# A change to a kernel

A Trainium2 kernel in raw Bass. Each change is traced through the code before it is run; then its result is given, and at the end why.

## The inputs

From the reference program:

~~~python
kernel_name = 'mk_early_fusion_d2_tok_img256_r4_f450c7'
~~~

The reference program's inputs, by name, type and shape:

~~~text
x: float32 [8, 64, 128, 64]
txt: float32 [8, 32, 64]
L0_tok_W: float32 [64, 1152]
L0_attn_w_qkv: float32 [64, 192]
L0_attn_b_qkv: float32 [192]
L0_attn_w_out: float32 [64, 64]
L0_attn_b_out: float32 [64]
L0_ffn_gate_w: float32 [64, 16]
L0_ffn_gate_b: float32 [16]
L0_ffn_w1: float32 [16, 64, 128]
L0_ffn_b1: float32 [16, 128]
L0_ffn_w2: float32 [16, 128, 64]
L0_ffn_b2: float32 [16, 64]
L0_ffn_gamma: float32 [64]
L0_ffn_beta: float32 [64]
L1_attn_E: float32 [64, 256]
L1_attn_Dx: float32 [256, 64]
L1_attn_Dy: float32 [256, 64]
L1_ffn_Wg: float32 [8, 64]
L1_ffn_bg: float32 [8]
L1_ffn_W1: float32 [8, 256, 64]
L1_ffn_b1: float32 [8, 256]
L1_ffn_W2: float32 [8, 64, 256]
L1_ffn_b2: float32 [8, 64]
~~~

## The kernel

This version passes the check below. Parts that the changes do not touch are left out, as marked.

~~~python
from contextlib import ExitStack
import numpy as np
import concourse.bass as bass
from concourse import mybir
from concourse.alu_op_type import AluOpType as ALU
F32 = mybir.dt.float32
BF16 = mybir.dt.bfloat16
U32 = mybir.dt.uint32
ACT = mybir.ActivationFunctionType
AX = mybir.AxisListType
P = 128
B, C, T, V, D = 8, 64, 128, 64, 64
STRIDE, PATCH = 8, 16
WIN = T // STRIDE
TXT = 32
TOK = V * WIN
SEQ = TOK + TXT
NT = -(-SEQ // P)
FULL = SEQ // P
CH = SEQ // 3
NC = SEQ // CH
HEADS, DH = 8, 8
QUAD = 4
HG = HEADS // QUAD
PARTS = 3
# ... lines 26 to 28 left out
KMAX = KS + PARTS
# ... lines 30 to 58 left out
class Program:
    def __init__(self, nc, ctx, arg, const, out):
        self.nc, self.ctx, self.arg, self.const, self.out = nc, ctx, arg, const, out
        self.hid = ctx.enter_context(nc.sbuf_tensor("hid", [P, B, NT, D], F32))
        self.eye = ctx.enter_context(nc.sbuf_tensor("eye", [P, P], F32))
        self.eye_bf = ctx.enter_context(nc.sbuf_tensor("eye_bf", [P, P], BF16))
        self.eps = ctx.enter_context(nc.sbuf_tensor("eps", [P, NT], F32))
        self.minus_half = ctx.enter_context(nc.sbuf_tensor("minus_half", [P, NT], F32))
        self.qk_scr = nc.dram_tensor("qk_scr", (B, 2, HEADS, PARTS, DH, SEQ), BF16, kind="Internal").ap()
        self.inv_scr = nc.dram_tensor("inv_scr", (B, HEADS, SEQ), F32, kind="Internal").ap()
        self.sum_scr = nc.dram_tensor("sum_scr", (B, HG, P, SEQ), F32, kind="Internal").ap()
        self.max_scr = nc.dram_tensor("max_scr", (B * HG, PARTS, QUAD * FULL + 1, P), BF16, kind="Internal").ap()
        self.sems, self.sem_ctx = [], ExitStack()
    def sem(self, name):
        self.sems.append(self.sem_ctx.enter_context(self.nc.semaphore(name)))
        return self.sems[-1]
    def software_dma_sem(self, name):
        return self.ctx.enter_context(self.nc.semaphore(name))
# ... lines 77 to 82 left out
def load_quad(g, sp, half_in, b, p, q, keys):
    heads = slice(p * QUAD, p * QUAD + QUAD)
    r = 64 * p
    for k, (qa, _) in enumerate(PAIRS):
        sp.dma_start(q[r + k * DH:r + k * DH + DH, :, :], g.qk_scr[b, 0, heads, qa, :, :].rearrange("h d t -> d h t")).then_inc(half_in[b % 2][p], 16)
    for lo, n in SHARE:
        sp.dma_start(keys[r + lo * DH:r + (lo + n) * DH, :, :],
                     g.qk_scr[b, 1, heads, 0:n, :, :].rearrange("h a d t -> (a d) h t")).then_inc(half_in[b % 2][p], 16)
def set_ones(do, keys, ones_set):
    for p in range(HG):
        rows = keys[64 * p + 32:64 * p + 64, :, :].rearrange("p h t -> p (h t)").bitcast(U32)
        do.memset(rows, 0x3F803F80).then_inc(ones_set, 1)
def tokens_project_stage(g, v_all, first):
    nc, arg, hid = g.nc, g.arg, g.hid
    x, W = arg["x"], arg["L0_tok_W"]
    NB = B // 2
    PIECES = 4
    TP = T // PIECES
    NR = 2 * (PATCH // 2 + 1)
    OJ, OI = 4, D // 4
    QH = FULL // 2
    consts_in, w_in, txt_in, bias_in = g.sem("consts_in"), g.sem("w_in"), g.software_dma_sem("txt_in"), g.sem("bias_in")
    w_folded, w_kept = g.sem("w_folded"), g.sem("w_kept")
    mixed, mix_kept, swung, swing_kept = g.sem("mixed"), g.sem("mix_kept"), g.sem("swung"), g.sem("swing_kept")
    x_in = [g.sem(f"x_in{s}") for s in range(2)]
    padded, projected, evacuated = g.sem("padded"), g.sem("projected"), g.sem("evacuated")
# ... lines 109 to 115 stand in the diff
    t_turned, t_xT, t_qk, t_v, t_kept, t_part, t_rest, t_sent = (
        g.sem("t_" + n) for n in ("turned", "xT", "qk", "v", "kept", "part", "rest", "sent"))
    with ExitStack() as c:
        sb = lambda n, s, d=F32: c.enter_context(nc.sbuf_tensor(n, s, d))
        ps = lambda n, s: c.enter_context(nc.psum_tensor(n, s, F32))
        dft = sb("dft", [P, 32])
        w_raw, w_mix = sb("w_raw", [P, OI, C]), sb("w_mix", [P, OI, 2, C])
        w_fold = sb("w_fold", [P, PATCH, OJ, OI])
        less_last, wq_raw, wq = sb("a_less_last", [P, P]), sb("a_wq_raw", [P, 3 * D]), sb("a_wq", [P, 3 * D])
        xt = [sb(f"xt{s}", [P, T + STRIDE, V]) for s in range(2)]
        tokT = sb("tokT", [P, 2, 512])
# ... lines 127 to 133 stand in the diff
        txT = sb("t_xT", [P, NB * TXT])
        tq_part = [sb(f"t_qk_part{i}", [P, B, TXT], BF16) for i in range(PARTS)]
        tq_rest = sb("t_qk_rest", [P, B, TXT])
        p_a, p_b = ps("a_p_a", [P, 4, 512]), ps("a_p_b", [P, 4, 512])
        p_tok, p_turn, p_x = p_a[:, 0:2, :], p_a[:, 2, :], p_a[:, 3, :]
        p_qk, p_v = p_b[:, 0:2, :], p_b[:, 2:4, :]
        block = c.enter_context(nc.Block())
        row_half = lambda e: slice(e * D, e * D + D)
        by_half = lambda v: v.rearrange("p (r i) d -> p r i d", r=2)
        @block.sync
        def _(sp):
            def load(m):
                for k in range(PIECES):
                    sp.dma_start(xt[m % 2][:, k * TP:k * TP + TP, :].rearrange("p t v -> p (t v)"),
                                 x[2 * m:2 * m + 2, :, k * TP:k * TP + TP, :].rearrange("b c t v -> (b c) (t v)")).then_inc(x_in[m % 2], 16)
# ... lines 149 to 155 stand in the diff
            sp.wait_ge(consts_in, 48)
            load(0)
            sp.wait_ge(w_kept, 1)
            for e in range(2):
                sp.dma_start(wq[e * D + D - 1:e * D + D, :], arg["L0_attn_b_qkv"].rearrange("(a n) -> a n", a=1)).then_inc(bias_in, 16)
            load(1)
            for m in range(1, NB + 1):
                if m == 1:
                    for i in range(PARTS):
                        sp.wait_ge(t_part, i + 1)
                        for b in range(B):
                            sp.dma_start(g.qk_scr[b, :, :, i, :, TOK:SEQ].rearrange("a h d t -> (a h) d t"), tq_part[i][:, b, :]).then_inc(t_sent, 16)
                if m + 1 < NB:
                    sp.wait_ge(projected, m)
                    load(m + 1)
                send(2 * m - 2)
                send(2 * m - 1)
                if 2 <= m <= 3:
                    if m == 2:
                        sp.wait_ge(ones_set[0], 2)
                        sp.wait_ge(t_sent, 16 * PARTS * B)
# ... lines 177 to 184 stand in the diff
            pool.dma_start(hid[0:TXT, :, FULL, :], arg["txt"].rearrange("b t d -> t b d")).then_inc(txt_in, 16)
            nc.gpsimd.memset(xn[:, :, :, :, D - 1:D], 1.0).then_inc(set_up, 1)
            nc.gpsimd.memset(txn[:, :, :, D - 1:D], 1.0).then_inc(set_up, 1)
            nc.gpsimd.memset(v_all[:, :, 0:FULL, :, DH:DH + 1], 1.0).then_inc(set_up, 1)
            nc.gpsimd.memset(v_all[:, :, FULL, :, :], 0.0).then_inc(set_up, 1)
            for h in range(HEADS):
                r = 32 * (h % QUAD)
                pool.wait_ge(set_up, 4 + h)
                nc.gpsimd.memset(v_all[r:r + 32, :, FULL, h, DH:DH + 1], 1.0).then_inc(set_up, 1)
            def pad(m):
                pool.wait_ge(x_in[m % 2], 16 * PIECES * (m // 2 + 1))
                nc.gpsimd.tensor_copy(xt[m % 2][:, T:T + STRIDE, :], xt[m % 2][:, T - 1:T, :].to_broadcast([P, STRIDE, V])).then_inc(padded, 1)
            def scale(b):
                e = b % 2
                pool.wait_ge(moments, FULL * (b + 1))
                nc.gpsimd.tensor_tensor(rs[:, e, 1, :], mv[:, e, :, 1], g.eps[:, 0:FULL], ALU.add).then_inc(rstd, 1)
                pool.wait_ge(rstd, 2 * b + 1)
                nc.gpsimd.tensor_tensor(rs[:, e, 0, :], rs[:, e, 1, :], g.minus_half[:, 0:FULL], ALU.pow).then_inc(rstd, 1)
# ... lines 203 to 208 left out
            set_ones(nc.gpsimd, k_first, ones_set[0])
            pool.wait_ge(ones_set[0], 2)
# ... lines 211 to 217 left out
        def _(pe):
# ... lines 219 to 266 left out
            def qk(b):
                pe.wait_ge(xT_ready, b + 1)
                pe.wait_ge(rest, b) if b else pe.wait_ge(t_rest, 1)
                for r in range(2):
                    last = nc.tensor.matmul(p_qk[:, r, :], wq[row_half(r), 0:2 * D], xT[row_half(r), b % 2, :], start=True, stop=True)
                last.then_inc(qk_done, 1)
            def values(b):
                pe.wait_ge(v_kept, b) if b else pe.wait_ge(t_kept, 2 * QUAD)
# ... lines 275 to 284 left out
            def text_products():
                pe.wait_ge(t_xT, 1)
                pe.wait_ge(bias_in, 32)
                for e in range(2):
                    last = nc.tensor.matmul(p_qk[:, e, 0:NB * TXT], wq[row_half(e), 0:2 * D], txT[row_half(e), :], start=True, stop=True)
                last.then_inc(t_qk, 1)
                for i in range(NB):
                    for q in range(QUAD):
# ... lines 293 to 324 left out
        def _(act):
            for j in range(OJ):
                act.dma_start(w_raw[32 * j:32 * j + NR, :, :], W[OI * j:OI * j + OI, :].rearrange("o (r c) -> r o c", c=C)).then_inc(w_in, 16)
            act.dma_start(less_last[:], g.const["less_last"]).then_inc(consts_in, 16)
            for e in range(2):
                act.dma_start(wq_raw[e * D:e * D + D, :], arg["L0_attn_w_qkv"]).then_inc(w_in, 16)
            def evacuate(b):
                act.wait_ge(projected, b // 2 + 1)
                if b >= 2:
                    act.wait_ge(turned, b - 1)
                nc.scalar.copy(tokT[:, b % 2, :].rearrange("p (v n) -> p v n", n=WIN),
                               p_tok[:, b % 2, :].rearrange("p (n v) -> p v n", n=WIN)).then_inc(evacuated, 1)
            def store(b):
                act.wait_ge(turned, b + 1)
                nc.scalar.copy(hid[:, b, 0:FULL, :].rearrange("p (h q) d -> p q h d", h=2),
                               p_turn.rearrange("p (q h d) -> p q h d", q=4, h=2)).then_inc(stored, 1)
            def untangle(b):
                act.wait_ge(xn_turned, b + 1)
                if b >= 2:
                    act.wait_ge(v_done, b - 1)
# ... lines 345 to 353 stand in the diff
                    act.wait_ge(set_up, 4 + HEADS)
                nc.scalar.copy(v_all[:, b, 0:FULL, :, 0:DH].rearrange("p (r i) h d -> p r (i h) d", r=2),
# ... lines 356 to 364 stand in the diff
            for q in range(2):
                nc.scalar.copy(w_mix[:, q * OJ:q * OJ + OJ, :, :].rearrange("p i e c -> p (i e c)"), p_a[:, q, :]).then_inc(mix_kept, 1)
            act.wait_ge(swung, 1)
            for q in range(2):
                nc.scalar.copy(w_fold[:, :, :, q * OJ:q * OJ + OJ].rearrange("p k j i -> p i j k"),
                               p_b[:, q, :].rearrange("p (i j k) -> p i j k", i=4, j=4)[:, :, :, 0:PATCH]).then_inc(swing_kept, 1)
            act.wait_ge(t_turned, 1)
            nc.scalar.copy(txT[:, :], p_x[:, 0:NB * TXT]).then_inc(t_xT, 1)
            act.wait_ge(t_qk, 1)
            nc.scalar.copy(tq_part[0][:, :, :].rearrange("p (i e) n -> p e i n", e=2),
                           p_qk[:, :, 0:NB * TXT].rearrange("p e (i n) -> p e i n", n=TXT)).then_inc(t_part, 1)
            act.wait_ge(t_rest, 1)
            nc.scalar.copy(tq_part[1][:, :, :], tq_rest[:, :, :]).then_inc(t_part, 1)
            for m in range(1, NB + 1):
                b = 2 * m - 2
                evacuate(b)
                evacuate(b + 1)
                store(b)
# ... lines 383 to 389 left out
        def _(dve):
# ... lines 391 to 401 left out
            nc.vector.tensor_tensor(tcen[:, :, :], hid[0:TXT, :, FULL, :], tmv[:, :, 0:1].to_broadcast([TXT, B, D]), ALU.subtract).then_inc(t_centred, 1)
# ... lines 403 to 417 left out
            nc.vector.tensor_tensor(tq_rest[:, :, :].rearrange("p (i e) n -> p e i n", e=2), p_qk[:, :, 0:NB * TXT].rearrange("p e (i n) -> p e i n", n=TXT),
                                    tq_part[0][:, :, :].rearrange("p (i e) n -> p e i n", e=2), ALU.subtract).then_inc(t_rest, 1)
            dve.wait_ge(t_v, 1)
            for q in range(QUAD):
                r = slice(32 * q, 32 * q + 32)
                for e in range(2):
                    nc.vector.tensor_copy(v_all[r, :, FULL, :, 0:DH].rearrange("p (i e) (a q) d -> p e q i a d", e=2, q=QUAD)[:, e, q, :, :, :],
                                          p_v[r, e, 0:NB * D].rearrange("p (i a q d) -> p q i a d", i=NB, q=QUAD, d=DH)[:, q, :, :, :]).then_inc(t_kept, 1)
            dve.wait_ge(t_part, 2)
            nc.vector.tensor_tensor(tq_part[2][:, :, :], tq_rest[:, :, :], tq_part[1][:, :, :], ALU.subtract).then_inc(t_part, 1)
# ... lines 428 to 432 left out
                for t in range(FULL):
                    nc.vector.bn_stats(st[:, b % 2, t, :], hid[:, b, t, :]).then_inc(stats, 1)
            def gather(b):
                dve.wait_ge(stats, FULL * (b + 1))
                for t in range(FULL):
                    nc.vector.bn_aggr(mv[:, b % 2, t, :], st[:, b % 2, t, :]).then_inc(moments, 1)
            def centre(b):
                dve.wait_ge(moments, FULL * (b + 1))
                nc.vector.tensor_tensor(cen[:, b % 2, :, :], hid[:, b, 0:FULL, :], wide(mv[:, b % 2, :, 0], D), ALU.subtract).then_inc(centred, 1)
            def normalise(b):
                dve.wait_ge(rstd, 2 * b + 2)
                dve.wait_ge(centred, b + 1)
                if b >= 2:
                    dve.wait_ge(xn_turned, b - 1)
                nc.vector.tensor_tensor(xn[:, b % 2, :, :, 0:D - 1].rearrange("p i r d -> p r i d"), by_half(cen[:, b % 2, :, 0:D - 1]),
                                        by_half(wide(rs[:, b % 2, 0, :], D - 1)), ALU.mult).then_inc(normed, 1)
            def subtract_first(b):
# ... lines 450 to 462 stand in the diff
                gather(b)
                centre(b)
                measure(b + 1)
                normalise(b)
                gather(b + 1)
                centre(b + 1)
                normalise(b + 1)
                for e in range(2):
                    subtract_first(b + e)
                    third_part(b + e)
def wait_alone(engine, sem, value, alone):
    engine.wait_ge(sem, value)
    engine.sem_inc(alone, 1)
def layernorm_stats(nc, dve, n, src, st, mv, sems):
    stats_done, moments_done, rstd_done, alone = sems
    for t in range(NT):
        nc.vector.bn_stats(st[:, t, :], src(t)).then_inc(stats_done, 1)
# ... lines 480 to 482 left out
def layernorm_apply(nc, dve, n, src, dst, mv, sems, rows_done, twice=False):
    dve.wait_ge(sems[2], 2 * n + 2)
    for t in range(NT):
        rows = src(t) if not twice else src(t).unsqueeze(1).to_broadcast([P, 2, D])
        nc.vector.tensor_scalar(dst(t), rows, mv[:, t, 0:1], mv[:, t, 2:3], ALU.subtract, ALU.mult)\
# ... lines 488 to 498 left out
def attend_stage(g, v_all, own, steps, late_ctx, first):
    nc = g.nc
    NQ = B * HG
    QN = SEQ - TOK
    WIDE = 512
    PR_RING, S_RING = 12, 3
    FULL_ROWS = QUAD * FULL
    ROWS = FULL_ROWS + 1
    UNITS = [(a, jt, q) for a in range(2) for jt in range(NT) for q in range(QUAD if jt < FULL else 1)] + [(2, 0, 0), (2, 4, 0), (2, FULL, 0)]
# ... lines 508 to 511 left out
    MS = FULL_ROWS + 3
    half_in, ones_set = first["half_in"], first["ones_set"]
# ... lines 514 to 522 left out
    keep = lambda n, s: late_ctx.enter_context(nc.sbuf_tensor(n, s, F32))
# ... lines 524 to 554 left out
    def project(pe, b, out, out_text):
        r = slice(b % 2 * D, b % 2 * D + D)
        pe.wait_ge(w_in, 48)
        pe.wait_ge(att_ready, b + 1)
        for t in range(FULL):
            nc.tensor.matmul(out[:, t * D:t * D + D], attT[r, t * P:t * P + P], w_out[r, :], start=True, stop=True)
        return nc.tensor.matmul(out_text[0:TXT, 0:D], attT[r, TOK:SEQ], w_out[r, :], start=True, stop=True)
    def add_rows(dve, b, out, out_text):
        dve.wait_ge(biased, B + 1)
        nc.vector.tensor_tensor(g.hid[:, b, 0:FULL, :].rearrange("p t d -> p (t d)"), g.hid[:, b, 0:FULL, :].rearrange("p t d -> p (t d)"),
                                out, ALU.add).then_inc(joined, 1)
        nc.vector.tensor_tensor(g.hid[0:TXT, b, FULL, :], g.hid[0:TXT, b, FULL, :], out_text[0:TXT, 0:D], ALU.add).then_inc(joined, 1)
        dve.wait_ge(joined, 2 * b + 2)
    own["late"] = (load_sums, spread_inverse, invert, divide, project, add_rows)
    with ExitStack() as c:
        sb = lambda n, s, d=F32: c.enter_context(nc.sbuf_tensor(n, s, d))
        ps = lambda n, s: c.enter_context(nc.psum_tensor(n, s, F32))
        q_st = [first["q"], sb("b_q1", [P, QUAD, SEQ], BF16)]
# ... lines 573 to 579 stand in the diff
        max_row = sb("b_max_row", [ROWS, PARTS, P], BF16)
        bias = sb("c_bias", [P, D])
        p_m = ps("b_p_m", [P, 2, 2, 512])
        p_s = ps("b_p_s", [P, S_RING, 512])
        p_o = ps("b_p_o", [P, 512])
        own["fold"] = (p_m[:, 0, 0, :], p_m[:, 0, 1, :], p_m[:, 1, 0, :])
        own["p_g"], own["p_l"] = p_m[:, 1, 1, :], p_m[:, 1, 0, :]
        sync_steps, pool_steps, tensor_steps, scalar_steps, vector_steps = steps
        block = c.enter_context(nc.Block())
        TURN, JOIN = MS, MS + 1
        TEXT_KEYS, TEXT_ROWS, TEXT_END = FULL_ROWS, FULL_ROWS + 1, FULL_ROWS + 2
        HEAD = 7
        GROUPS = [u for u in range(US) if UNITS[u][0] < 2 and UNITS[u][1] < FULL and UNITS[u][2] == 0]
        TEXT = [u for u in range(US) if UNITS[u][0] < 2 and UNITS[u][1] == FULL]
        TAIL = [u for u in range(US) if UNITS[u][0] == 2]
        BLOCK_END = [u for u in LAST if u + 1 not in TEXT and u not in TAIL[:-1]]
        SLOTS, alone, paired, turn_sums_at = [], {}, {}, {}
        def slot(j, x):
# ... lines 598 to 608 left out
        for x in range(FULL_ROWS + 3):
# ... lines 610 to 614 left out
        for j in range(NQ):
# ... lines 616 to 618 left out
            for n, u in enumerate(GROUPS):
# ... lines 620 to 624 left out
                for at in range(0, 2 if n in (12, 14) else 4, 2):
                    paired_at(U + at, j + 1 + y // FULL_ROWS, y % FULL_ROWS)
# ... lines 627 to 634 left out
            for u in TAIL[:-1]:
                by_itself_at(US * j + u, j + 1 + y // FULL_ROWS, y % FULL_ROWS)
                y += 1
        slot_of = {step: X for X, step in enumerate(SLOTS)}
# ... lines 639 to 644 left out
        def load_head(sp, j):
            b, p = divmod(j, HG)
            h, r = p * QUAD, 64 * (1 - p)
            if j >= 2 * HG:
                sp.wait_ge(rows_free, slot_of[j - HG, HEAD - 1] + 1)
            for a, (lo, n) in enumerate(SHARE):
                sp.dma_start(q_head[r + lo * DH:r + (lo + PARTS - a) * DH, :],
                             g.qk_scr[b, 0, h, a, :, :].unsqueeze(0).to_broadcast([PARTS - a, DH, SEQ])).then_inc(head_in[p], 16)
                sp.dma_start(k_head[r + lo * DH:r + (lo + n) * DH, :],
                             g.qk_scr[b, 1, h, 0:n, :, :].rearrange("a d t -> (a d) t")).then_inc(head_in[p], 16)
        def send_max(sp, j):
            b, p = divmod(j, HG)
            s, r = b % 2, 64 * p + KS
            sp.wait_ge(max_copied, j + 1)
            sp.dma_start(g.max_scr[j, :, :, :].rearrange("a r i -> r a i"), max_row[:, :, :]).then_inc(max_sent, 16)
            sp.wait_ge(max_sent, 16 * (j + 1))
            for a in range(PARTS):
                sp.dma_start(q_st[s][r + a:r + a + 1, :, 0:TOK],
                             g.max_scr[j, a:a + 1, 0:FULL_ROWS, :].rearrange("a (h t) i -> a h (t i)", t=FULL)).then_inc(max_in[p], 16)
            sp.dma_start(q_st[s][r:r + PARTS, :, TOK:SEQ],
                         g.max_scr[j, :, FULL_ROWS, :].rearrange("a (q i) -> a q i", q=QUAD)).then_inc(max_in[p], 16)
# ... lines 666 to 671 stand in the diff
            for e in range(2):
                sp.dma_start(w_out[e * D:e * D + D, :], g.arg["L0_attn_w_out"]).then_inc(w_in, 16)
            sp.dma_start(bias[:, :], g.arg["L0_attn_b_out"].rearrange("(a d) -> a d", a=1).to_broadcast([P, D])).then_inc(w_in, 16)
            load_experts, load_biases, spread_out, spread_in, _ = sync_steps(sp)
            load_head(sp, HG)
            send_max(sp, 0)
            for j in range(NQ):
                b, p = divmod(j, HG)
                if j + 1 < NQ:
                    send_max(sp, j + 1)
                joins = p == HG - 1 and b + 1 < B
                if joins:
                    load_sums(sp, b)
                if b + 2 < B:
                    sp.wait_ge(pv_done, US * (j + 1))
                    load_quad(g, sp, half_in, b + 2, p, q_st[b % 2], k_st[b % 2])
                if j + HG + 1 < NQ:
                    load_head(sp, j + HG + 1)
                if joins:
                    spread_inverse(sp, b)
                if j == NQ - 3:
                    load_experts()
                if j == NQ - 1:
                    load_biases()
                    spread_out(0)
# ... lines 697 to 702 stand in the diff
                nc.gpsimd.tensor_tensor(g.hid[:, b, 0:FULL, :], g.hid[:, b, 0:FULL, :], bias[:, :].unsqueeze(1).to_broadcast([P, FULL, D]), ALU.add)\
                    .then_inc(biased, 1)
            nc.gpsimd.tensor_tensor(g.hid[0:TXT, :, FULL, :], g.hid[0:TXT, :, FULL, :], bias[0:TXT, :].unsqueeze(1).to_broadcast([TXT, B, D]), ALU.add)\
                .then_inc(biased, 1)
            clear_biases, set_ones_column, rstd_of, _ = pool_steps(pool)
            clear_biases()
            set_ones_column(pool)
            for n in range(NQ * SUMS):
                j, a = divmod(n, SUMS)
                b, p = divmod(j, HG)
                w = WIDE if a < 2 else QN
                if n == NQ * SUMS - SUMS - 2:
                    rstd_of(0)
                    rstd_of(1)
                pool.wait_ge(sum_copied, n + 1)
                pool.dma_start(g.sum_scr[b, p, :, a * WIDE:a * WIDE + w], sums[:, n % 2, 0:w]).then_inc(sum_sent[n % 2], 16)
                if j % HG == 0 and j and a == 0:
                    divide(pool, b - 1)
        @block.scalar
        def _(act):
            def copy_sums(n):
# ... lines 724 to 728 left out
                nc.scalar.copy(sums[:, n % 2, 0:w], p_o[:, 0:w]).then_inc(sum_copied, 1)
            _, _, _, soften, _, _ = scalar_steps(act, nc.scalar.copy)
# ... lines 731 to 747 left out
        def _(dve):
            def rows_there(X):
                if X in pair_of:
                    dve.wait_ge(scored, pair_of[X] + 1)
                else:
                    dve.wait_ge(rows_full, by_itself.index(X) + 1)
            def row_max(j, x):
                X = slot_of[j, x]
                rows_there(X)
                s = X % 2
                if x < FULL_ROWS:
                    nc.vector.tensor_reduce(m3[:, x, 0:1], p_m[:, s, :, :].rearrange("p k n -> p (k n)"), axis=AX.X, op=ALU.max).then_inc(rows_free, 1)
                elif x == FULL_ROWS:
                    nc.vector.tensor_reduce(m3[:, 0:FULL_ROWS, 1], p_m[:, s, :, :].rearrange("p k (r n) -> p (k r) n", n=QN), axis=AX.X, op=ALU.max)\
                        .then_inc(rows_free, 1)
                elif x == FULL_ROWS + 1:
                    nc.vector.tensor_reduce(m3[:, FULL_ROWS, 0:1], p_m[:, s, :, :].rearrange("p k n -> p (k n)"), axis=AX.X, op=ALU.max).then_inc(rows_free, 1)
                else:
                    nc.vector.tensor_reduce(m3[:, FULL_ROWS, 1:2], p_m[:, s, 0, 0:QN], axis=AX.X, op=ALU.max).then_inc(rows_free, 1)
            def max_parts(j):
                dve.wait_ge(rows_free, max(slot_of[j, x] for x in range(MS)) + 1)
                nc.vector.tensor_reduce(neg_max[:, :], m3[:, :, :], axis=AX.X, op=ALU.max, negate=True).then_inc(max_step, 1)
# ... lines 770 to 772 left out
                nc.vector.tensor_tensor(max_rest[:, :], neg_max[:, :], max_part[:, 0, :], ALU.subtract).then_inc(max_step, 1)
# ... lines 774 to 776 left out
                nc.vector.tensor_tensor(max_part[:, 2, :], max_rest[:, :], max_part[:, 1, :], ALU.subtract).then_inc(max_step, 2)
            def turned(j):
                X = slot_of[j, TURN]
                rows_there(X)
                if j >= 1:
                    dve.wait_ge(max_sent, 16 * j)
                nc.vector.tensor_copy(max_row[:, :, :].rearrange("r a i -> r (a i)"),
                                      p_m[0:ROWS, X % 2, 0, :].bitcast(BF16)[:, 0:PARTS * P]).then_inc(max_copied, 1)
# ... lines 785 to 787 left out
            def join(b):
                X = slot_of[b, JOIN]
                rows_there(X)
                add_rows(dve, b, p_m[:, X % 2, 0, :], p_m[:, X % 2, 1, :])
                dve.sem_inc(rows_free, 1)
            keep_weights, double, untangle, _, keep_gates, _ = scalar_steps(dve, nc.vector.tensor_copy)
            measure, gather, normalise, rank, choose, _ = vector_steps(dve)
            def gate_first_batch():
                dve.wait_ge(joined, 2 * (B - 1))
                measure(0)
                gather(0)
                normalise(0)
                double(0)
                measure(1)
                gather(1)
                normalise(1)
                keep_weights()
                for k in range(3):
                    untangle(0, k)
                double(1)
                rank(0, 0)
                rank(0, 1)
                choose(0, 0)
                choose(0, 1)
# ... lines 812 to 817 stand in the diff
                    join(j)
                elif x == TURN:
                    turned(j)
                else:
                    row_max(j, x)
                    left[j] -= 1
                    if left[j] == 0:
                        max_parts(j)
            gate_first_batch()
        @block.tensor
        def _(pe):
            def rows_ready(j, x):
                X = slot_of[j, x]
                if x == 0 and from_copy(j, x):
                    pe.wait_ge(head_in[j % HG], HEAD_IN * (j // HG))
                if x == (HEAD if j >= HG else 0):
                    pe.wait_ge(half_in[j // HG % 2][j % HG], HALF_IN * (j // HG // 2 + 1))
                if x == TURN:
                    pe.wait_ge(max_step, 6 * j + 6)
                if X >= 2:
                    pe.wait_ge(rows_free, X - 1)
# ... lines 839 to 852 left out
            def rows(j, x):
# ... lines 854 to 860 left out
                elif x < FULL_ROWS:
                    for k in range(2):
                        last = piece(j, x, k)
                elif x == TEXT_KEYS:
                    for y in range(FULL_ROWS):
                        i, t = divmod(y, FULL)
                        bank, at = divmod(y * QN, 512)
                        last = nc.tensor.matmul(out[:, bank, at:at + QN], q_st[s][r, i, t * P:t * P + P], k_st[s][r, i, TOK:SEQ],
                                                start=True, stop=True)
                elif x < TURN:
                    for bank, lo, w in [(0, 0, WIDE), (1, WIDE, WIDE)] if x == TEXT_ROWS else [(0, TOK, QN)]:
                        for i in range(QUAD):
                            last = nc.tensor.matmul(out[32 * i:32 * i + 32, bank, 0:w], q_st[s][r, i, TOK:SEQ], k_st[s][r, i, lo:lo + w],
                                                    start=True, stop=True)
                else:
                    for a in range(PARTS):
                        last = nc.tensor.transpose(out[0:ROWS, 0, :].bitcast(BF16)[:, a * P:a * P + P], max_part[:, a, :], g.eye_bf[:])
# ... lines 878 to 881 left out
            def score(j, u):
# ... lines 883 to 892 left out
                elif a < 2:
                    for i in range(QUAD):
                        last = nc.tensor.matmul(out[32 * i:32 * i + 32, :], k_st[s][r, i, TOK:SEQ], q_st[s][r, i, a * WIDE:a * WIDE + WIDE],
                                                start=True, stop=True)
                elif jt < FULL:
                    for t in range(4):
                        for i in range(QUAD):
                            last = nc.tensor.matmul(out[:, (t * QUAD + i) * QN:(t * QUAD + i) * QN + QN], k_st[s][r, i, (jt + t) * P:(jt + t) * P + P],
                                                    q_st[s][r, i, TOK:SEQ], start=True, stop=True)
                else:
                    for i in range(QUAD):
                        last = nc.tensor.matmul(out[32 * i:32 * i + 32, 0:QN], k_st[s][r, i, TOK:SEQ], q_st[s][r, i, TOK:SEQ], start=True, stop=True)
                last.then_inc(scored, 1)
            def weigh(j, lo, hi):
# ... lines 907 to 913 left out
                if a < 2:
                    for i in range(QUAD):
                        slot = (US * j + (lo + i if jt < FULL else lo)) % PR_RING
                        last = nc.tensor.matmul(p_o[32 * i:32 * i + DH + 1, :], v[:, jt, p * QUAD + i, :], prob[:, slot, :],
                                                start=(jt == 0), stop=(jt == FULL), skip_group_check=True)
                else:
                    slot = (US * j + lo) % PR_RING
                    for t in range(4 if jt < FULL else 1):
                        for i in range(QUAD):
                            at = (t * QUAD + i) * QN if jt < FULL else 0
                            last = nc.tensor.matmul(p_o[32 * i:32 * i + DH + 1, 0:QN], v[:, jt + t, p * QUAD + i, :], prob[:, slot, at:at + QN],
# ... lines 925 to 964 left out
def moe_phase(g, c, pre, E, H, w1_arg, b1_arg, w2_arg, b2_arg, gate_w, gate_b, keep, acc, send, feed, place):
# ... lines 966 to 984 left out
    gated, hidden_done, relu_done, summed, sum_copied, sent = (
        g.sem(pre + n) for n in ("gated", "hidden", "relu", "summed", "sum_copied", "sent"))
    c_scr = nc.dram_tensor(pre + "c_scr", (B, E, SEQ), F32, kind="Internal").ap()
    FIRST_GROUP = [0] + [max(0, (b - 1) * GB - 4) for b in range(1, B)]
    BIAS_GROUP = [5] + [first + 10 for first in FIRST_GROUP[1:]]
# ... lines 990 to 1016 left out
    sb = lambda n, s, d=F32: place[n] if n in place else c.enter_context(nc.sbuf_tensor(pre + n, s, d))
# ... lines 1018 to 1041 left out
    def sync_steps(sp):
# ... lines 1043 to 1061 left out
        def spread_out(b):
            sp.wait_ge(kept, 2 * b + 2)
            sp.dma_start(c_scr[b, :, 0:TOK].rearrange("e (t p) -> t e p", p=P), cT[:, :]).then_inc(c_sent, 16)
            sp.dma_start(c_scr[b, :, TOK:SEQ], cT_text[:, :]).then_inc(c_sent, 16)
# ... lines 1066 to 1075 left out
        def send_out(b):
            sp.wait_ge(misc_free, out_use(b, 1) + 1)
            sp.dma_start(g.out[b, 0:TOK, :].rearrange("(t p) d -> p t d", p=P), acc[b][:, 0:FULL, :]).then_inc(sent, 16)
            sp.dma_start(g.out[b, TOK:SEQ, :], acc[b][0:TXT, FULL, :]).then_inc(sent, 16)
        def main():
# ... lines 1081 to 1086 left out
            if send:
                send_out(B - 1)
                sp.wait_ge(sent, 32 * B)
# ... lines 1090 to 1124 left out
    def tensor_steps(pe):
# ... lines 1126 to 1158 left out
        def first(i):
# ... lines 1160 to 1191 left out
        def main():
            pe.wait_ge(set_up, 3)
            for it in range(B):
                for gi in range(GB):
# ... lines 1196 to 1209 left out
                    first(i)
# ... lines 1211 to 1216 left out
    def scalar_steps(act, copy):
        def double(b):
# ... lines 1219 to 1222 left out
            copy(xn[:, :, :, 0:D - 1], normal(b)[:, :, 0:D - 1].unsqueeze(2).to_broadcast([P, NT, 2, D - 1]))\
                .then_inc(doubled, 1)
        def untangle(b, j):
# ... lines 1226 to 1229 left out
            copy(own["xd"][b % 3][:, 512 * j:512 * j + n], own["p_g"][:, 0:n]).then_inc(misc_free, 1)
# ... lines 1231 to 1233 left out
        def keep_gates(b):
# ... lines 1235 to 1238 left out
            copy(cT[:, :], own["p_g"][0:FULL * E, 0:P]).then_inc(kept, 1)
            copy(cT_text[:, :], own["p_g"][0:E, P:P + TXT]).then_inc(kept, 1)
# ... lines 1241 to 1247 left out
        def copy_sum(k):
# ... lines 1249 to 1252 left out
            nc.scalar.copy(own["yT"][:, a * CH:a * CH + CH], own["p_y"][:, 0:CH]).then_inc(sum_copied, 1)
        def keep_weights():
            act.wait_ge(folded, 1)
            for k in range(2):
                copy(w1[:, :, :].rearrange("p r h -> p (r h)")[:, k * 512:k * 512 + 512], own["fold"][k][:, 0:512]).then_inc(w_copied, 1)
            copy(gw[:, :], own["fold"][2][:, 0:E]).then_inc(w_copied, 1)
# ... lines 1259 to 1277 left out
    def vector_steps(dve):
# ... lines 1279 to 1288 left out
        def normalise(b):
            dve.wait_ge(moments, NT * (b + 1))
            nc.vector.tensor_tensor(cen[:, :, :], hid[:, b, :, :], wide(mv[:, :, 0], D), ALU.subtract).then_inc(centred, 1)
# ... lines 1292 to 1296 left out
        def rank(b, part):
            if part == 0:
# ... lines 1299 to 1307 left out
                nc.vector.tensor_tensor(gap[:, :], top[:, :, 1], top[:, :, 0], ALU.subtract).then_inc(gap_ready, 1)
            if part == 1:
                for t in range(NT):
                    nc.vector.max_index(top_at[:, t, :], top[:, t, :], logit[:, t, :]).then_inc(best, 1)
        def choose(b, part):
            if part == 0:
# ... lines 1314 to 1327 left out
            if part == 1:
# ... lines 1329 to 1371 left out
        def main(answers):
            scale(0)
            for it in range(B):
                for gi in range(GB):
# ... lines 1376 to 1396 left out
                    for part, k in enumerate(CHOOSE):
                        for b in gating(i, k):
                            choose(b, part)
# ... lines 1400 to 1421 left out
    def main(chunks, stale, answers=None):
        with ExitStack() as c2:
            sb = lambda n, s: c2.enter_context(nc.sbuf_tensor(pre + n, s, F32))
            ps = lambda n, s: c2.enter_context(nc.psum_tensor(pre + n, s, F32))
# ... lines 1426 to 1432 left out
            block = c2.enter_context(nc.Block())
# ... lines 1434 to 1453 left out
            def _(act):
                _, _, _, _, _, run = scalar_steps(act, nc.scalar.copy)
# ... lines 1456 to 1466 left out
def feed_buffers(g, c, sums, twos):
    sb = lambda n, s: c.enter_context(g.nc.sbuf_tensor("f_" + n, s, F32))
# ... lines 1469 to 1501 left out
def feed_normalise(g, pool, feed, k, n, out, rows):
    nc, mv, step = g.nc, feed["mv"][:, k, :, :], feed["step"][k]
    pool.wait_ge(step, n)
    nc.gpsimd.tensor_tensor(out, rows, mv[:, :, 0:1].to_broadcast([P, NT, D]), ALU.subtract).then_inc(step, 1)
# ... lines 1506 to 1532 left out
def recall_buffers(g, c, late):
    sb = lambda n, s: c.enter_context(g.nc.sbuf_tensor("k_" + n, s, F32))
    keep = lambda n, s: late.enter_context(g.nc.sbuf_tensor("k_" + n, s, F32))
    v_sb, v_st, v_mv = keep("v_sb", [P, 2, NT, D]), keep("v_st", [P, NT, 6]), keep("v_mv", [P, NT, 4])
    return {"rate": sb("rate", [P, RATES, SEQ]), "tri": sb("tri", [P, P]), "fade": sb("fade", [P, 2, NT]),
# ... lines 1538 to 1545 left out
            "den_scr": g.nc.dram_tensor("den_scr", (B, SEQ), F32, kind="Internal").ap(),
# ... lines 1547 to 1554 left out
def level_of(g, dve, rows, level, bufs, sem, part):
# ... lines 1556 to 1560 left out
    if part == 0:
        nc.vector.tensor_scalar(by_chunk(scaled), level, 1.0 / L1_EPS, 1.0, ALU.mult, ALU.min).then_inc(step, 1)
        nc.vector.memset(total[:, 0:1], 0.0).then_inc(step, 1)
    if part == 1:
        dve.wait_ge(step, n0 + 2)
        nc.vector.tensor_scalar(small, scaled, 1.0, G, ALU.is_lt, ALU.mult).then_inc(step, 1)
    if part == 2:
        dve.wait_ge(step, n0 + 3)
        nc.vector.tensor_tensor_scan(total[:, 1:SEQ + 1], small, scaled, 0.0, ALU.mult, ALU.add).then_inc(step, 1)
    if part == 3:
# ... lines 1571 to 1575 left out
def load_levels(g, sp, k, lo, hi, level, part):
    sp.wait_ge(k["level"], LEVEL_STEPS * (part + 1))
    sp.dma_start(k["den_scr"][lo:hi, :], level).then_inc(k["den_sent"], 16)
    sp.wait_ge(k["den_sent"], 16 * (part + 1))
    sp.dma_start(k["den"][0:(hi - lo) * SPREAD, :], k["den_scr"][lo:hi, :].rearrange("b (s n) -> (b s) n", s=SPREAD)).then_inc(k["den_in"], 16)
def send_rates(g, sp, k, rate_scr, lo, hi, part):
    sp.wait_ge(k["inverted"], part + 1)
    sp.dma_start(rate_scr[lo:hi, :].rearrange("b (s n) -> (b s) n", s=SPREAD), k["inverse"][0:(hi - lo) * SPREAD, :]).then_inc(k["rate_sent"], 16)
    sp.wait_ge(k["rate_sent"], 16 * (part + 1))
def invert_levels(g, dve, k, lo, hi, part):
    dve.wait_ge(k["den_in"], 16 * (part + 1))
    if part:
        dve.wait_ge(k["rate_sent"], 16 * part)
# ... lines 1589 to 1592 left out
def drive_block(g, u_all, feed, rate_scr, k, p_sum, own, steps):
# ... lines 1594 to 1599 left out
    with ExitStack() as c:
        ps = lambda n, s: c.enter_context(nc.psum_tensor("h_" + n, s, F32))
# ... lines 1602 to 1609 left out
        block = c.enter_context(nc.Block())
# ... lines 1611 to 1690 left out
        def _(act):
            def keep(pr, i):
# ... lines 1693 to 1696 left out
                nc.scalar.copy(vT[:, pr % 2, lo * P:hi * P], turn_bank(pr, i)[:, 0:(hi - lo) * P]).then_inc(vT_ready, 1)
# ... lines 1698 to 1703 left out
            nc.scalar.copy(dxT.rearrange("p f n -> p (f n)"), p_turn[:, 0:2 * P]).then_inc(w_ready, 1)
# ... lines 1705 to 1716 left out
            nc.scalar.copy(k["dyT"][0:D, :, :].rearrange("p a n -> p (a n)"), p_turn[0:D, 0:2 * P]).then_inc(y_ready, 1)
            nc.scalar.mul(k["eT"][:, :, :].rearrange("p a d -> p (a d)"), p_turn[:, 2 * P:2 * P + 2 * D], 1.0 / DECAY).then_inc(y_ready, 1)
            keep_weights, _, _, _, _, _ = scalar_steps(act, nc.scalar.copy)
            keep_weights()
        @block.vector
        def _(dve):
# ... lines 1723 to 1727 left out
            def level(part):
                level_of(g, dve, EARLY, p_sum[0:EARLY, :, 0:CH], early, (k["copied"], k["level"], 0), part)
# ... lines 1730 to 1738 left out
            for part in (0, 1, 2):
                level(part)
# ... lines 1741 to 1750 left out
def answer_add(g, pool, kb, b):
# ... lines 1752 to 1758 left out
    nc.gpsimd.tensor_tensor(v, v, wide(v_mv[:, :, 0:1]), ALU.subtract).then_inc(v_step, 1)
# ... lines 1760 to 1773 left out
def recall_answer_block(g, x_all, vn_all, rate_scr, feed, kb, trio, own, steps):
# ... lines 1775 to 1783 left out
    with ExitStack() as c:
        sb = lambda n, s, d=F32: c.enter_context(nc.sbuf_tensor("k_" + n, s, d))
        ps = lambda n, s: c.enter_context(nc.psum_tensor("k_" + n, s, F32))
# ... lines 1787 to 1800 left out
        block = c.enter_context(nc.Block())
# ... lines 1802 to 1949 left out
        def _(act):
            def x_copy(b, t):
# ... lines 1952 to 1955 left out
                nc.scalar.copy(xr[:, m % 2, :], p_t[:, 0:2 * P]).then_inc(x_rows, 1)
# ... lines 1957 to 1959 left out
            def laT_copy(b, k):
                act.wait_ge(la_turned, 3 * b + k + 1)
                act.wait_ge(cored, KW * b)
                nc.scalar.copy(laT[0:D, 3 * k * P:3 * k * P + 3 * P], p_y[0:D, 0:3 * P]).then_inc(laT_ready, 1)
            def a_copy(b, last):
# ... lines 1965 to 1968 left out
                nc.scalar.copy(dst, src).then_inc(a_kept, 1)
            def v_copy(b):
# ... lines 1971 to 1973 left out
                nc.scalar.copy(v_sb[:, b % 2, FULL, :], p_last[:, D:2 * D]).then_inc(v_kept, 1)
                nc.scalar.copy(v_sb[:, b % 2, 0:FULL, :], p_v[:, :, :]).then_inc(v_kept, 1)
            _, double, untangle, soften, keep_gates, _ = scalar_steps(act, nc.scalar.copy)
# ... lines 1977 to 2011 left out
        def _(dve):
# ... lines 2013 to 2037 left out
            def la_centre(b):
                dve.wait_ge(la_turned, 3 * b)
                nc.vector.tensor_tensor(la[:, :, :], a_sb[:, b % 2, :, :], wide(a_mv[:, :, 0:1]), ALU.subtract).then_inc(la_step, 1)
# ... lines 2041 to 2048 left out
            def level(part):
                level_of(g, dve, B - EARLY, late_level, late, (kb["copied"], kb["level"], LEVEL_STEPS), part)
# ... lines 2051 to 2116 left out
                if b >= 3:
                    if t == 3:
                        answer_rows(g, dve, kb, b - 3, (0, 1, 2, 3, 4))
                    if t == 4:
                        answer_rows(g, dve, kb, b - 3, (5, 6, 7, 8))
                    if t == 7:
                        answer_moments(g, dve, kb, b - 3)
def all_stages(g):
    nc, arg = g.nc, g.arg
    with ExitStack() as c:
        sb = lambda n, s: c.enter_context(nc.sbuf_tensor(n, s, F32))
        rate_scr = nc.dram_tensor("rate_scr", (B, SEQ), F32, kind="Internal").ap()
        c2 = ExitStack()
        v_all = sb("v_all", [P, B, NT, HEADS, DH + 1])
        g.other_sems()
        xn_twos = sb("d_xn_all", [P, TWOS, NT, 2, D])
        xn_all = [xn_twos[:, b // 2, :, b % 2, :] for b in range(B)]
        feed = feed_buffers(g, c, xn_all, xn_twos)
# ... lines 2135 to 2140 stand in the diff
        first["q"], first["k"] = (both[:, s * QUAD * SEQ // 2:(s + 1) * QUAD * SEQ // 2].bitcast(BF16).rearrange("p (h t) -> p h t", h=QUAD) for s in range(2))
        tokens_project_stage(g, v_all, first)
        g.swap_sems()
        own, first_experts, steps = moe_phase(g, c2, "d_", 16, 128, arg["L0_ffn_w1"], arg["L0_ffn_b1"], arg["L0_ffn_w2"], arg["L0_ffn_b2"],
                                              arg["L0_ffn_gate_w"], arg["L0_ffn_gate_b"], xn_all, xn_all, False, feed, {})
        own["spare"] = both
        g.swap_sems()
        attend_stage(g, v_all, own, steps, c2, first)
        g.swap_sems()
        stale, stale_ctx = g.kept
        vn_all = v_all[:, :, :, :, :].rearrange("p b t h e -> p b t (h e)")[:, :, :, 0:D]
        feed["vn"] = vn_all
        first_experts((1, 2), stale)
        c2.close()
        stale_ctx.close()
        x_all = sb("m_x_all", [P, B, 2, SEQ])
        place = {
            "c_wide": x_all[:, 0:4, :, :].rearrange("p (s r) f t -> p s (r f) t", s=2),
# ... lines 2159 to 2165 left out
        with ExitStack() as c3:
            buffers = recall_buffers(g, c3, c)
            trio = c3.enter_context(nc.psum_tensor("k_trio", [P, 3, 512], F32))
# ... lines 2169 to 2200 left out
~~~

## The check

Each version is built for the chip and then run in the instruction-level simulator with its race detector on. The run must end, and the outputs must be finite and agree with the reference within bounds. A version can fail by a data race, a semaphore race, a deadlock, NaN or inf, wrong values, a read of memory that it has not written, or a refusal by the build. The simulator fills memory that was never written with NaN and refuses most reads of bytes that still belong to an earlier tile.

## Change 1, to the kernel above

~~~diff
--- before.py
+++ after.py
@@ -109,7 +109,7 @@
     turned, stored, zeroed, eye_ready, set_up = g.sem("turned"), g.sem("stored"), g.sem("zeroed"), g.sem("eye_ready"), g.sem("set_up")
     stats, moments, rstd, centred, normed = (g.sem("a_" + n) for n in ("stats", "moments", "rstd", "centred", "normed"))
     xn_turned, xT_ready, qk_done, v_done, v_kept = (g.sem("a_" + n) for n in ("xn_turned", "xT_ready", "qk_done", "v_done", "v_kept"))
-    part, sent = [g.sem(f"a_part{i}") for i in range(PARTS)], [g.sem(f"a_sent{i}") for i in range(PARTS)]
+    part, sent = [g.sem(f"a_part{i}") for i in range(PARTS)], first["sent"]
     rest = g.sem("a_rest")
     t_stats, t_moments, t_rstd, t_centred, t_normed = (g.sem("t_" + n) for n in ("stats", "moments", "rstd", "centred", "normed"))
     half_in, ones_set, q_first, k_first = first["half_in"], first["ones_set"], first["q"], first["k"]
@@ -127,7 +127,7 @@
         st, mv, rs = sb("a_st", [P, 2, FULL, 6]), sb("a_mv", [P, 2, FULL, 2]), sb("a_rs", [P, 2, 2, FULL])
         cen, xn = sb("a_cen", [P, 2, FULL, D]), sb("a_xn", [P, 2, QH, 2, D])
         xT = sb("a_xT", [P, 2, 512])
-        qk_part = [sb(f"a_qk_part{i}", [P, TOK], BF16) for i in range(PARTS)]
+        qk_part = [[sb(f"a_qk_part{e}{i}", [P, TOK], BF16) for i in range(PARTS)] for e in range(2)]
         qk_rest = sb("a_qk_rest", [P, TOK])
         tst, tmv, trs = sb("t_st", [TXT, B, 6]), sb("t_mv", [TXT, B, 2]), sb("t_rs", [TXT, 2, B])
         tcen, txn = sb("t_cen", [TXT, B, D]), sb("t_xn", [TXT, NB, 2, D])
@@ -149,7 +149,7 @@
             def send(b):
                 for i in range(PARTS):
                     sp.wait_ge(part[i], b + 1)
-                    sp.dma_start(g.qk_scr[b, :, :, i, :, 0:TOK].rearrange("a h d t -> (a h) d t"), qk_part[i][:, :]).then_inc(sent[i], 16)
+                    sp.dma_start(g.qk_scr[b, :, :, i, :, 0:TOK].rearrange("a h d t -> (a h) d t"), qk_part[b % 2][i][:, :]).then_inc(sent[i], 16)
             sp.dma_start(dft[:], g.const["dft"]).then_inc(consts_in, 16)
             sp.dma_start(g.eye[:], g.const["eye"]).then_inc(consts_in, 16)
             sp.wait_ge(w_in, 96)
@@ -177,8 +177,6 @@
                         for i in range(PARTS):
                             sp.wait_ge(sent[i], 16)
                     load_quad(g, sp, half_in, 0, m - 2, q_first, k_first)
-            for i in range(PARTS):
-                sp.wait_ge(sent[i], 16 * B)
         @block.gpsimd
         def _(pool):
             pool.wait_ge(zeroed, 1)
@@ -345,9 +343,9 @@
                 nc.scalar.copy(xT[:, b % 2, :], p_x).then_inc(xT_ready, 1)
             def first_part(b):
                 act.wait_ge(qk_done, b + 1)
-                if b:
-                    act.wait_ge(sent[0], 16 * b)
-                nc.scalar.copy(qk_part[0][:, :].rearrange("p (r n) -> p r n", r=2), p_qk).then_inc(part[0], 1)
+                if b >= 2:
+                    act.wait_ge(sent[0], 16 * (b - 1))
+                nc.scalar.copy(qk_part[b % 2][0][:, :].rearrange("p (r n) -> p r n", r=2), p_qk).then_inc(part[0], 1)
             def keep_values(b):
                 act.wait_ge(v_done, b + 1)
                 if b == 0:
@@ -356,9 +354,9 @@
                                p_v[:, :, 0:QH * D].rearrange("p r (k d) -> p r k d", d=DH)).then_inc(v_kept, 1)
             def second_part(b):
                 act.wait_ge(rest, b + 1)
-                if b:
-                    act.wait_ge(sent[1], 16 * b)
-                nc.scalar.copy(qk_part[1][:, :], qk_rest[:, :]).then_inc(part[1], 1)
+                if b >= 2:
+                    act.wait_ge(sent[1], 16 * (b - 1))
+                nc.scalar.copy(qk_part[b % 2][1][:, :], qk_rest[:, :]).then_inc(part[1], 1)
             act.wait_ge(w_folded, 1)
             nc.scalar.copy(wq[:, :], p_b[:, 0, 0:3 * D]).then_inc(w_kept, 1)
             act.wait_ge(mixed, 1)
@@ -450,13 +448,13 @@
                 dve.wait_ge(part[0], b + 1)
                 if b:
                     dve.wait_ge(part[2], b)
-                nc.vector.tensor_tensor(qk_rest[:, :].rearrange("p (r n) -> p r n", r=2), p_qk, qk_part[0][:, :].rearrange("p (r n) -> p r n", r=2),
+                nc.vector.tensor_tensor(qk_rest[:, :].rearrange("p (r n) -> p r n", r=2), p_qk, qk_part[b % 2][0][:, :].rearrange("p (r n) -> p r n", r=2),
                                         ALU.subtract).then_inc(rest, 1)
             def third_part(b):
                 dve.wait_ge(part[1], b + 1)
-                if b:
-                    dve.wait_ge(sent[2], 16 * b)
-                nc.vector.tensor_tensor(qk_part[2][:, :], qk_rest[:, :], qk_part[1][:, :], ALU.subtract).then_inc(part[2], 1)
+                if b >= 2:
+                    dve.wait_ge(sent[2], 16 * (b - 1))
+                nc.vector.tensor_tensor(qk_part[b % 2][2][:, :], qk_rest[:, :], qk_part[b % 2][1][:, :], ALU.subtract).then_inc(part[2], 1)
             for m in range(1, NB + 1):
                 b = 2 * m - 2
                 measure(b)
@@ -573,7 +571,10 @@
         k_st = [first["k"], sb("b_k1", [P, QUAD, SEQ], BF16)]
         q_head, k_head = sb("b_q_head", [P, SEQ], BF16), sb("b_k_head", [P, SEQ], BF16)
         prob = sb("b_prob", [P, PR_RING, WIDE])
-        m3 = sb("b_m3", [P, ROWS, 2])
+        m3 = first["m3"]
+        def parts_sent(engine):
+            for i in range(PARTS):
+                engine.wait_ge(first["sent"][i], 16 * B)
         neg_max = sb("b_neg_max", [P, ROWS])
         max_rest = sb("b_max_rest", [P, ROWS])
         max_part = sb("b_max_part", [P, PARTS, ROWS], BF16)
@@ -666,6 +667,7 @@
         MAX_IN = 16 * (PARTS + 1)
         @block.sync
         def _(sp):
+            parts_sent(sp)
             sp.wait_ge(ones_set[1], 2)
             for p in range(HG):
                 load_quad(g, sp, half_in, 1, p, q_st[1], k_st[1])
@@ -697,6 +699,7 @@
                     spread_in(0, (0,))
         @block.gpsimd
         def _(pool):
+            parts_sent(pool)
             set_ones(nc.gpsimd, k_st[1], ones_set[1])
             pool.wait_ge(w_in, 48)
             for b in range(B):
@@ -812,6 +815,8 @@
                 keep_gates(0)
             left = [MS] * NQ
             for X, (j, x) in enumerate(SLOTS):
+                if X == FULL_ROWS:
+                    parts_sent(dve)
                 if X in turn_sums_at:
                     invert(dve, turn_sums_at[X])
                 if x == JOIN:
@@ -2135,6 +2140,8 @@
         g.swap_sems()
         first = {
             "half_in": [[g.sem(f"b_half_in{s}{q}") for q in range(HG)] for s in range(2)],
+            "sent": [g.sem(f"a_sent{i}") for i in range(PARTS)],
+            "m3": c2.enter_context(nc.sbuf_tensor("b_m3", [P, QUAD * FULL + 1, 2], F32)),
             "ones_set": [g.sem(f"b_ones_set{s}") for s in range(2)],
         }
         both = c2.enter_context(nc.sbuf_tensor("b_qk0", [P, QUAD * SEQ], F32))
~~~

### Trace

1. The diff, hunk by hunk.
   - L109: `sent` comes from `first["sent"]` instead of being made in the stage.
   - L127: `qk_part` becomes two sets of three [P, 1024] BF16 tiles.
   - L149: `send(b)` reads `qk_part[b % 2][i]` and still increments `sent[i]`.
   - L177: the closing waits `sent[i] >= 16 * B` leave the first stage's sync block.
   - L345, L356: `first_part` and `second_part` write set `b % 2` and wait `sent >= 16*(b-1)` from b = 2.
   - L450: `subtract_first` and `third_part` use set `b % 2`, with the same new wait on `sent[2]`.
   - L573: `m3` comes from `first`, and `parts_sent(engine)` waits three times for 128.
   - L666, L697, L812: `parts_sent` runs at the start of sync, at the start of gpsimd, and on vector before slot X = 32.
   - L2135: three semaphores and `b_m3` [P, 33, 2] are made in `all_stages`.

2. Shapes. TOK = 64*16 = 1024, SEQ = 1056, FULL = 8, FULL_ROWS = 32 and ROWS = 33. `b_m3` has QUAD*FULL+1 = 33 rows, equal to ROWS. The extra tiles cost 3*1024*2 = 6144 bytes per partition in the first stage, and `b_m3` costs 264. The sizes in `feed_buffers`, whose tiles live through that stage, are left out, so the exact total cannot be formed. Its visible large pieces include `xt` 69632, `v_all` 20736, `hid` 18432, `xn_twos` 18432, `both` 16896 and `w_mix` 8192, which together stay below about 208 KiB. Operand kinds are unchanged: ScalarE and VectorE write BF16 in SBUF, and a DMA reads it.

3. Names and first writes. `qk_part[b%2][0]` is written by `first_part(b)`, and `subtract_first(b)` reads it after `part[0] >= b+1`. `qk_part[b%2][1]` is written by `second_part(b)`, and `third_part(b)` reads it after `part[1] >= b+1`. All three parts are sent after `part[i] >= b+1`. Every index agrees, so no tile is read before its write.

4. `qk_rest` stays single. `subtract_first(b)` waits `part[2] >= b`, the end of `third_part(b-1)`. `second_part(b-1)` read `qk_rest` too, and `third_part(b-1)` waited `part[1] >= b`. The rewrite is therefore ordered. `p_qk` is reused under `pe.wait_ge(rest, b)`: `rest = b` means `subtract_first(b-1)` is done, and it had waited for `first_part(b-1)`. That closes.

5. Which sends can be in flight together? Before the change, `first_part(1)` waited `sent[0] >= 16`, so `part[0] = 2` implied send 0 had landed, and send 1 was issued only then. At each wait for 16*b, exactly b DMAs had been issued on `sent[0]`.

6. After the change, by hand for i = 0:
   - b = 0: no wait, `part[0]` = 1, DMA 0 issued (+16 on `sent[0]`).
   - b = 1: `if b >= 2` is false, so `first_part(1)` writes set 1 as soon as `qk_done >= 2`. `part[0]` = 2, and sync passes `sp.wait_ge(part[0], 2)` and issues DMA 1 (+16 on the same `sent[0]`).
   - b = 2: scalar waits `sent[0] >= 16`, then overwrites set 0, which DMA 0 reads.

   Does anything between the two issues wait for DMA 0? In the sync block at m = 1, `send(0)` is followed directly by `send(1)`. `send(1)` waits only for `part[i] >= 2`. The chains behind those go through `first_part(1)`, `second_part(1)` and `third_part(1)`, none of which now waits on `sent`. The text sends use `t_sent` and come before `send(0)`. Nothing orders DMA 1 after DMA 0's completion.

7. So at the b = 2 wait up to two DMAs can be adding to `sent[0]`, with a total of 32 and a threshold of 16. Could the shared queue make the count sound? The Trainium skill, on DMA semaphores, states that completion is not FIFO per issuing engine, and that with two DMAs in flight on one semaphore a wait for the first multiple of 16 can pass on increments from the later one. It asks for one semaphore per slot in flight. Both sends come from sync and span 128 partitions, but neither fact gives an order across SDMA engines. The wait for 16 can be met by some of DMA 0's increments plus some of DMA 1's, while DMA 0 still reads set 0.

8. Middle trip, b = 4: the wait is `sent[0] >= 48`, and DMAs 0 to 3 may be issued, for a total of 64. DMA 3 is issued after `part[0] >= 4`, whose writer waited for `sent[0] >= 32`. DMAs 2 and 3 can be outstanding together, so the same ambiguity holds. Last trip, b = 7: the wait is 96 with DMA 6 possibly outstanding beside DMA 5. `sent[1]` and `sent[2]` repeat the pattern in `second_part` and `third_part`.

9. The sync engine's own wait at m = 2: `sp.wait_ge(sent[i], 16)` runs after `send(2)` and `send(3)` are issued, then `load_quad(..., 0, 0, ...)` reads `qk_scr[0]` from DRAM. Before the change, `part[0] >= 4` already implied `sent[0] >= 48`. Now it implies only a count of 32 or more, with sends 2 and 3 possibly adding to it. Send 0's landing rests on the same mixed counts.

   Some other multi-buffered traffic in the code splits its counters: `x_in[m % 2]`, `sum_sent[n % 2]` and `half_in[b % 2][p]`. `sent[i]` was not split by `b % 2`.

10. The stage border. Do the attend stage's tiles overwrite `qk_part` while sends are pending? Sync waits 128 on all three before `load_quad(1)`, which reads `qk_scr[1]` and writes `q_st[1]` and `k_st[1]`. Gpsimd waits before `set_ones(k_st[1])`. The value 128 is the total of 8 DMAs of 16, so no ambiguity arises there. The first vector slots write `m3`, now outside the reused space. `neg_max` and the rest come in `max_parts`, which needs all 35 row slots of j = 0 and so comes after X = 32. The slot order lines are left out, but a turn of 35 rows cannot finish before X = 34.

11. Scalar writes `prob` after `score`. Score's waits are left out, but the maxima that `q_st` needs arrive through `send_max`, issued by sync after `parts_sent`. The scalar block's own lines are also partly left out.

12. Deadlock: all 24 sends are issued before the first block ends, so the 128 waits need no later instruction. `send(7)` needs `part` = 8, whose writers wait for 96, from six issued sends. No cycle appears. The semaphores in `first` stand beside `half_in`, which survives into the attend stage in the same way.

13. Weighing. Buffer indices, the stage border and the moved `m3` hold as far as printed. The fault is the doubled depth on an undivided counter: from b = 2 on, `act.wait_ge(sent[0], 16 * (b - 1))` can be met by increments of either of two unordered DMAs. It is met first at b = 2 in `first_part`. The overwrite of set 0 under DMA 0 is the data side of the same fault, but the ambiguous wait comes before it. The forecast is a semaphore race.

Verdict before the run: it fails with a semaphore race (chance of passing: 10 in 100).

### Result

The version failed with a semaphore race.

~~~text
SemaphoreRace: Activation (I-857) waits for semaphore $114 a_sent0 >= 16, which can be met by SP (I-100) (incremented it to 16) and also by SP (I-106) (incremented it to 32): on hardware the wait may pass after either.
~~~

## Trying a fix

Step 7 found this fault: SP I-100 is DMA 0 and SP I-106 is DMA 1, both on `a_sent0`, and Activation I-857 is the `>= 16` wait of `first_part(2)`. Each part needs one counter per tile set, including the waits of steps 8 to 10.

~~~diff
--- before.py
+++ after.py
@@ -150,5 +150,5 @@
                 for i in range(PARTS):
                     sp.wait_ge(part[i], b + 1)
-                    sp.dma_start(g.qk_scr[b, :, :, i, :, 0:TOK].rearrange("a h d t -> (a h) d t"), qk_part[b % 2][i][:, :]).then_inc(sent[i], 16)
+                    sp.dma_start(g.qk_scr[b, :, :, i, :, 0:TOK].rearrange("a h d t -> (a h) d t"), qk_part[b % 2][i][:, :]).then_inc(sent[b % 2][i], 16)
             sp.dma_start(dft[:], g.const["dft"]).then_inc(consts_in, 16)
             sp.dma_start(g.eye[:], g.const["eye"]).then_inc(consts_in, 16)
@@ -176,5 +176,5 @@
                         sp.wait_ge(t_sent, 16 * PARTS * B)
                         for i in range(PARTS):
-                            sp.wait_ge(sent[i], 16)
+                            sp.wait_ge(sent[0][i], 16)
                     load_quad(g, sp, half_in, 0, m - 2, q_first, k_first)
         @block.gpsimd
@@ -345,5 +345,5 @@
                 act.wait_ge(qk_done, b + 1)
                 if b >= 2:
-                    act.wait_ge(sent[0], 16 * (b - 1))
+                    act.wait_ge(sent[b % 2][0], 16 * (b // 2))
                 nc.scalar.copy(qk_part[b % 2][0][:, :].rearrange("p (r n) -> p r n", r=2), p_qk).then_inc(part[0], 1)
             def keep_values(b):
@@ -356,5 +356,5 @@
                 act.wait_ge(rest, b + 1)
                 if b >= 2:
-                    act.wait_ge(sent[1], 16 * (b - 1))
+                    act.wait_ge(sent[b % 2][1], 16 * (b // 2))
                 nc.scalar.copy(qk_part[b % 2][1][:, :], qk_rest[:, :]).then_inc(part[1], 1)
             act.wait_ge(w_folded, 1)
@@ -454,5 +454,5 @@
                 dve.wait_ge(part[1], b + 1)
                 if b >= 2:
-                    dve.wait_ge(sent[2], 16 * (b - 1))
+                    dve.wait_ge(sent[b % 2][2], 16 * (b // 2))
                 nc.vector.tensor_tensor(qk_part[b % 2][2][:, :], qk_rest[:, :], qk_part[b % 2][1][:, :], ALU.subtract).then_inc(part[2], 1)
             for m in range(1, NB + 1):
@@ -575,5 +575,6 @@
         def parts_sent(engine):
             for i in range(PARTS):
-                engine.wait_ge(first["sent"][i], 16 * B)
+                for e in range(2):
+                    engine.wait_ge(first["sent"][e][i], 16 * (B // 2))
         neg_max = sb("b_neg_max", [P, ROWS])
         max_rest = sb("b_max_rest", [P, ROWS])
@@ -2141,5 +2142,5 @@
         first = {
             "half_in": [[g.sem(f"b_half_in{s}{q}") for q in range(HG)] for s in range(2)],
-            "sent": [g.sem(f"a_sent{i}") for i in range(PARTS)],
+            "sent": [[g.sem(f"a_sent{e}{i}") for i in range(PARTS)] for e in range(2)],
             "m3": c2.enter_context(nc.sbuf_tensor("b_m3", [P, QUAD * FULL + 1, 2], F32)),
             "ones_set": [g.sem(f"b_ones_set{s}") for s in range(2)],
~~~

Before set `b % 2` is rewritten, exactly `b // 2` sends have been issued on its counter, so each threshold equals the issued total. At m = 2 the wait for 16 is safe because send 2 is ordered after send 0's increments. The final waits are 64 on six counters. Three more semaphores could exceed the supply, and tiles of the attend stage in left-out lines may still meet pending sends; both seem less likely than a pass. Chance of passing: 84 in 100.

The patched version passed the check.

The pass confirms that one counter per tile set clears the race and that six counters and the final waits of 64 fit. It is a cure: two sends stay in flight, and no order beyond the tile reuse is added. The price is three more semaphores. The sync wait at m = 2 and the final waits were not tested alone, and the patched version was not run on a chip. No other printed place shows this slip.

## Why change 1 failed

A wait for a count is sound if every increment it does not count is ordered after the wait or after the increments it counted. The message names a wait that breaks this rule: DMA 1's increments are ordered neither after the `>= 16` wait nor after DMA 0's increments. The Trainium skill's DMA page supports this: completion is not FIFO per issuing engine. Before the change, the wait for `16 * b` held each next send back. A chip could be harmed: set 0 may be overwritten while DMA 0 still reads it (not run).

The trace in hindsight. The forecast was right, and steps 6 and 7 decided it. Recounted, 6144 and 264 bytes, 48 at b = 4, 96 at b = 7 and 128 at the border all hold. Step 9's doubt about the sync wait for 16 is settled in the patched version: the wait still follows sends 2 and 3, but on `sent[0][i]`, where only sends 0 and 2 have been issued, and send 2 follows a writer that waited for send 0. The pass also supports the border and `m3` closings of steps 10 and 12 in the simulator. The space reading in step 2 and the slot order and `prob` in steps 10 and 11 rested partly on left-out lines.

To carry over. When a DMA source is double-buffered and its reuse wait loosened by one trip, count the DMAs that may be in flight on the completion semaphore. If one of them can add an increment that the wait does not count, and that increment is ordered neither after the wait nor after the counted increments, the wait is unsound. One semaphore for each buffer, with its own count, mends it; a wait for the total of all the DMAs issued on a semaphore is sound as it stands.
